# A change to a kernel

A Trainium2 kernel in raw Bass. Each change is traced through the code before it is run; then its result is given, and at the end why.

## The inputs

From the reference program:

~~~python
kernel_name = 'mk_gnn_preln_d4_gnn_r16_d17e28'
~~~

The reference program's inputs, by name, type and shape:

~~~text
x: float32 [6250, 128]
src: int32 [200000]
dst: int32 [200000]
edge_type_8: int32 [200000]
node_type_4: int32 [6250]
L0_gnn_W_k: float32 [4, 128, 128]
L0_gnn_W_q: float32 [4, 128, 128]
L0_gnn_W_v: float32 [4, 128, 128]
L0_gnn_W_pre: float32 [4, 128, 128]
L0_gnn_W_a: float32 [4, 128, 128]
L0_gnn_rel_att: float32 [4, 8, 32, 32]
L0_gnn_rel_msg: float32 [4, 8, 32, 32]
L0_gnn_rel_pri: float32 [4, 8]
L0_gnn_skip: float32 [4]
L1_gnn_ln1_g: float32 [128]
L1_gnn_ln1_b: float32 [128]
L1_gnn_W: float32 [128, 128]
L1_gnn_att_src: float32 [4, 32]
L1_gnn_att_dst: float32 [4, 32]
L1_gnn_gat_b: float32 [128]
L1_gnn_ln2_g: float32 [128]
L1_gnn_ln2_b: float32 [128]
L1_gnn_w1: float32 [128, 256]
L1_gnn_b1: float32 [256]
L1_gnn_w2: float32 [256, 128]
L1_gnn_b2: float32 [128]
L2_gnn_weight: float32 [128, 128]
L2_gnn_bias: float32 [128]
L3_gnn_Wq: float32 [128, 128]
L3_gnn_Wk: float32 [128, 128]
L3_gnn_Wv: float32 [128, 128]
L3_gnn_Wo: float32 [128, 128]
L3_gnn_bo: float32 [128]
L3_gnn_W1: float32 [256, 128]
L3_gnn_b1: float32 [256]
L3_gnn_W2: float32 [128, 256]
L3_gnn_b2: float32 [128]
L3_gnn_bn1_w: float32 [128]
L3_gnn_bn1_b: float32 [128]
L3_gnn_bn2_w: float32 [128]
L3_gnn_bn2_b: float32 [128]
~~~

## The kernel

This version passes the check below. Parts that the changes do not touch are left out, as marked.

~~~python
from contextlib import ExitStack, contextmanager
import numpy as np
import concourse.bass as bass
from concourse import mybir
ALU = mybir.AluOpType
ACT = mybir.ActivationFunctionType
AX = mybir.AxisListType
F32 = mybir.dt.float32
BF16 = mybir.dt.bfloat16
I32 = mybir.dt.int32
P = 128
N = 6250
NT = -(-N // P)
NP = NT * P
TAIL = N - (NT - 1) * P
E = 200000
G = 4
GE = G * P
NG = -(-E // GE)
NV = -(-(NG + NT - 1) // G) * G
VC = 4
VP = NV // VC
D = 128
R = 8
T = 4
BIG = 1e30
# ... lines 27 to 29 left out
def bcast(ap, shape):
    return ap.unsqueeze(len(ap.shape)).broadcast_to(shape)
class Phase:
    def __init__(self, nc, name, ctx):
        self.nc, self.name, self.ctx, self.sems = nc, name, ctx, []
    def sb(self, name, shape, dt=F32):
        return self.ctx.enter_context(self.nc.sbuf_tensor(f"{self.name}_{name}", shape, dt))
    def ps(self, name, shape, dt=F32):
        return self.ctx.enter_context(self.nc.psum_tensor(f"{self.name}_{name}", shape, dt))
    def sem(self, name):
        self.sems.append(self.nc.alloc_semaphore(f"{self.name}_{name}"))
        return self.sems[-1]
# ... lines 42 to 50 left out
        self.eng, self.sem, self.n = eng, sem, 0
# ... lines 52 to 62 left out
def known(t, least):
    return not isinstance(t, int) or t >= least
class LayerNorm:
# ... lines 66 to 70 left out
    def vector(self, nc, dve):
# ... lines 72 to 75 left out
        nc.vector.tensor_tensor(self.out, self.x, bcast(self.mean[:], shape), ALU.subtract).then_inc(self.centred, 1)
        dve.wait_ge(self.squared, 1)
        link(nc.vector.reduce_sum(self.var[:], self.square, AX.X))
        nc.vector.tensor_scalar(self.var[:], self.var[:], 1.0 / D, LN_EPS, ALU.mult, ALU.add).then_inc(self.var_ready, 1)
# ... lines 80 to 83 left out
        last = nc.vector.tensor_tensor(self.out, self.out, bcast(self.rstd[:], shape), ALU.mult)
        if self.gamma is not None:
            link(last)
            rows = [P, NT, D]
            link(nc.vector.tensor_tensor(self.out, self.out, self.gamma.unsqueeze(1).broadcast_to(rows), ALU.mult))
            last = nc.vector.tensor_tensor(self.out, self.out, self.beta.unsqueeze(1).broadcast_to(rows), ALU.add)
        last.then_inc(self.done, 1)
# ... lines 91 to 95 left out
def plan_visits(nc, c, edge, dram, res):
    with phase(nc, "plan") as p:
        ends_i, ends_b, ends_f = p.sb("ends_i", [1, 2, NG], I32), p.sb("ends_b", [1, 2, NG], I32), p.sb("ends_f", [1, 2, NG])
        ones_row = p.sb("ones_row", [1, P])
        blk_first, n_blocks, csum, base, ones_g, junk = (
            p.sb(n, [P, NG]) for n in ("blk_first", "n_blocks", "csum", "base", "ones_g", "junk"))
        vis, tv, bv, shift = (p.sb(n, [VP, VC]) for n in ("vis", "tv", "bv", "shift"))
        tvi, bvi = p.sb("tvi", [VP, VC], I32), p.sb("bvi", [VP, VC], I32)
        git = p.sb("git", [P, NG])
        dst_g, src_g, et_g = (p.sb(n, [VP, VC, GE], I32) for n in ("dst_g", "src_g", "et_g"))
# ... lines 106 to 112 stand in the diff
        n_hist = (NG + 1) * G
        loaded, rows_ready, spread, steps, plan_ready, idx_stored = (
            p.sem(n) for n in ("loaded", "rows_ready", "spread", "steps", "plan_ready", "idx_stored"))
        gathered = [p.sem(f"gathered{k}") for k in range(VC)]
        made, stored, turned, taken = (p.sem(n) for n in ("made", "stored", "turned", "taken"))
        block_row_in = p.sem("block_row_in")
        with nc.Block() as block:
            @block.sync
            def _(sp):
                sp.dma_start(ends_i[:], edge["ends"].rearrange("(o k) g -> o k g", o=1)).then_inc(loaded, 16)
                sp.dma_start(vis[:], c["visit_ids"]).then_inc(loaded, 16)
                sp.dma_start(git[:], c["group_ids"][:, 0:NG].broadcast_to([P, NG])).then_inc(loaded, 16)
                sp.dma_start(his[:, 0:n_hist], edge["src"].rearrange("g e -> (g e)").rearrange("(p j) -> p j", p=P)).then_inc(loaded, 16)
                sp.wait_ge(plan_ready, 1)
                with nc.allow_non_contiguous_dma(reason="a few hundred block numbers, once"):
                    sp.dma_start(dram["blocks"].rearrange("(c p) -> p c", c=VC), bvi[:]).then_inc(idx_stored, 16)
                sp.wait_ge(idx_stored, 16)
                sp.dma_start(res["blocks"][:], dram["blocks"].rearrange("(o v) -> o v", o=1)).then_inc(block_row_in, 16)
                for k in range(VC):
                    sp.wait_ge(made, k + 1)
                    sp.dma_start(dram["feat"][k * VP:(k + 1) * VP], feat[:, k % 2]).then_inc(stored, 16)
                    sp.dma_start(dram["flag"][k * VP:(k + 1) * VP], flag[:, k % 2]).then_inc(stored, 16)
# ... lines 135 to 137 left out
            def _(pool):
                pool.wait_ge(plan_ready, 1)
                for k in range(VC):
                    for out, tab in ((dst_g, "dst"), (src_g, "src"), (et_g, "et")):
                        pool.indirect_dma_start(out[:, k, :], None, edge[tab],
                                                bass.IndirectOffsetOnAxis(ap=tvi[:, k:k + 1], axis=0)).then_inc(gathered[k], 16)
            @block.tensor
            def _(pe):
# ... lines 146 to 148 left out
                for k in range(VC):
# ... lines 150 to 152 left out
                    for ps, rows in zip(ps_t, (ia, ib, last)):
                        for g in range(G):
                            mm = nc.tensor.transpose(ps[:, g, :], rows[:, k % 2, g * P:(g + 1) * P], c["ident"][0:VP, 0:VP])
                    mm.then_inc(turned, 1)
            @block.vector
            def _(dve):
# ... lines 159 to 168 left out
                link(nc.vector.tensor_copy(res["src_lo"][:, 0:n_hist], lo_i[:, 0:n_hist]))
                link(nc.vector.tensor_copy(res["src_hi"][:, 0:n_hist], hi_i[:, 0:n_hist]))
# ... lines 171 to 193 left out
                for k in range(VC):
# ... lines 195 to 205 left out
                    link(nc.vector.tensor_copy(feat[:, s, 2, :], dl[:]))
                    link(nc.vector.memset(feat[:, s, 3:5, :], 1.0))
                    link(nc.vector.tensor_tensor(last[:, s, 0:GE - 1], dst_g[:, k, 1:GE], dst_g[:, k, 0:GE - 1], ALU.not_equal))
                    link(nc.vector.tensor_scalar(flag[:, s, 1:GE], last[:, s, 0:GE - 1], -BIG, None, ALU.mult))
                    link(nc.vector.memset(flag[:, s, 0:1], -BIG))
                    link(nc.vector.memset(last[:, s, GE - 1:GE], 1.0))
                    link(nc.vector.tensor_copy(ib[:, s, :], src_g[:, k, :]))
                    link(nc.vector.tensor_scalar(ia[:, s, :], ib[:, s, :], float(R), None, ALU.mult))
                    nc.vector.tensor_tensor(ia[:, s, :], ia[:, s, :], et_g[:, k, :], ALU.add).then_inc(made, 1)
                    take(k)
def edge_pass(nc, name, c, dram, res, table, idx, width, heads, dot, softmax, acc, q=None, hist=None):
    hd = D // heads if heads else D
# ... lines 218 to 232 stand in the diff
        run = p.sb("run", [4, GE])
        marked = p.sb("marked", [P, G, 5])
        absent = p.sb("absent", [P, 1])
        turns = p.sb("turns", [1, 2])
        top = p.sb("top", [P, 4])
        drop, fade = p.sb("drop", [P, 2, 4]), p.sb("fade", [P, 2, 4])
        wv = p.sb("wv", [P, 2, G, aw])
        lo_hot, hi_hot = p.sb("lo_hot", [P, 2, G, P], BF16), p.sb("hi_hot", [P, 2, G, NT], BF16)
        ps_pick, ps_pick_t = p.ps("ps_pick", [P, GE]), p.ps("ps_pick_t", [P, GE])
        if dot:
            ps_q = [p.ps("ps_q0", [P, GE]), p.ps("ps_q1", [P, GE])]
        else:
            ps_hist = p.ps("ps_hist", [P, 512])
            ps_q = [p.ps("ps_q", [P, 512])] * 2
# ... lines 247 to 254 stand in the diff
         sum_done, faded, acc_done, one, hot_done, hist_done, top_kept, gate) = (p.sem(n) for n in (
            "squares", "pick_done", "pick_t_done", "q_done", "prod_done", "logit_done", "turn_done", "run_done",
            "back_done", "marked_done", "top_part", "absent_done", "top_done", "drop_done", "ref_done", "gap_part",
            "gap_done", "weight_done", "wv_done", "fade_done", "sum_done", "faded", "acc_done", "one", "hot_done",
            "hist_done", "top_kept", "gate"))
        def visits(eng, body, ahead):
            for i in range(-ahead, RING):
                body(i, i % RING, i // RING)
# ... lines 263 to 275 stand in the diff
        with nc.Block() as block:
            @block.sync
            def _(sp):
# ... lines 279 to 297 stand in the diff
                nc.gpsimd.memset(turns[:], 0.0).then_inc(one, 1)
                pool.wait_ge(one, 1)
# ... lines 300 to 315 stand in the diff
                if hist is not None:
# ... lines 317 to 413 stand in the diff
                                act.wait_ge(acc_done, u - 1)
                            nc.scalar.activation(fade[:, s % 2, :], drop[:, s % 2, :], ACT.Exp).then_inc(fade_done, 1)
                        act.wait_ge(gap_done, u + 1)
                        if known(u, 2):
                            act.wait_ge(sum_done, u - 1)
                        nc.scalar.activation(wv4[:, s % 2, :, :, hd], gap[:].rearrange("p (g h) -> p g h", g=G), ACT.Exp).then_inc(weight_done, 1)
                visits(act, body, 1)
            @block.vector
            def _(dve):
                if hist is not None:
# ... lines 424 to 441 stand in the diff
                        dve.wait_ge(logit_done, u)
                    if dot:
                        nc.vector.tensor_tensor(prod[:].rearrange("p (g d) -> p g d", g=G), rows[:, s, :, 0:D],
                                                ps_q[s % 2][:].rearrange("p (g d) -> p g d", g=G), ALU.mult).then_inc(prod_done, 1)
                    else:
                        nc.vector.tensor_tensor(prod[:, 0:4 * G].rearrange("p (g h) -> p g h", g=G),
# ... lines 448 to 462 stand in the diff
                    nc.vector.tensor_scalar(absent[:], ps_top[:, 4:5], BIG, -BIG, ALU.mult, ALU.add).then_inc(absent_done, 1)
                    dve.wait_ge(absent_done, u + 1)
                    if known(u, 1):
                        dve.wait_ge(top_kept, u)
                    nc.vector.scalar_tensor_tensor(top[:], ps_top[:, 0:4], absent[:, 0:1], kept, ALU.add, ALU.max).then_inc(top_done, 1)
                    dve.wait_ge(top_done, u + 1)
                    nc.vector.tensor_tensor(drop[:, s % 2, :], kept, top[:], ALU.subtract).then_inc(drop_done, 1)
# ... lines 470 to 476 stand in the diff
                        dve.wait_ge(gap_part, u + 1)
                        nc.vector.tensor_scalar(gap[:], gap[:], 0.0, None, ALU.min).then_inc(gap_done, 1)
                    else:
# ... lines 480 to 486 stand in the diff
                        dve.wait_ge(fade_done, u + 1)
                        if known(u, 1):
                            dve.wait_ge(acc_done, u)
                        nc.vector.tensor_tensor(blk.rearrange("p (h w) -> p h w", w=hw), blk.rearrange("p (h w) -> p h w", w=hw),
                                                bcast(fade[:, s % 2, :], [P, heads, hw]), ALU.mult).then_inc(faded, 1)
                        dve.wait_ge(faded, u + 1)
                    elif known(u, 1):
                        dve.wait_ge(acc_done, u)
# ... lines 495 to 501 stand in the diff
                            else rows[:, s].rearrange("p g (h w) -> p g h w", w=hw)[:, :, :, 0:hd])
# ... lines 503 to 509 stand in the diff
                        dve.wait_ge(hist_done, 1)
                    for g in range(G):
                        nc.vector.tensor_scalar(lo_hot[:, s % 2, g, :], c["iota_bf"][:, 0:P], res["src_lo"][:, bass.ds(u * G + g, 1)],
                                                None, ALU.is_equal)
                        ins = nc.vector.tensor_scalar(hi_hot[:, s % 2, g, :], c["iota_bf"][:, 0:NT],
# ... lines 515 to 539 stand in the diff
                    nc.vector.tensor_copy(hist, ps_hist[:, 0:NT]).then_inc(one, 1)
class TurnedRows:
    def __init__(self, p, nc, c, x, typed=None, tag=""):
        self.nc, self.c, self.x, self.typed = nc, c, x, typed
        self.n = T if typed is not None else 1
        self.staged_rows = p.sb(tag + "staged_rows", [P, 2, self.n, D])
        self.rows = p.sb(tag + "turned_rows", [P, 2, self.n, P])
        self.ps = p.ps(tag + "ps_turned", [P, self.n, P])
        self.staged, self.turned, self.copied, self.made = (
            p.sem(tag + n) for n in ("staged", "turned", "copied", "made"))
    def stage(self, pool, t, s):
# ... lines 551 to 555 left out
        else:
            shape = [P, T, D]
            kinds = self.typed[:, bass.ds(t, 1), :].rearrange("p t y -> p (t y)")
            self.nc.gpsimd.tensor_tensor(self.staged_rows[:, s], tile.broadcast_to(shape), bcast(kinds, shape),
                                         ALU.mult).then_inc(self.staged, 1)
    def turn(self, pe, t, s):
# ... lines 562 to 564 left out
        for y in range(self.n):
            mm = self.nc.tensor.transpose(self.ps[:, y, :], self.staged_rows[:, s, y, :], self.c["ident"])
        mm.then_inc(self.turned, 1)
# ... lines 568 to 586 left out
def typed_tables(nc, c, w, h, typed, q, dram):
    with phase(nc, "l0pre") as p:
# ... lines 589 to 601 left out
        with nc.Block() as block:
# ... lines 603 to 628 left out
            def _(pe):
                pe.wait_ge(loaded, 80)
                pe.wait_ge(scaled, 1)
                def body(t, s, turn):
# ... lines 633 to 638 left out
                    for i in range(2):
                        for y in range(T):
                            mm = nc.tensor.matmul(ps_kv[:, i, 0:P], wkv[:, y, i, :], tr.rows[:, s, y, :], start=y == 0, stop=y == T - 1)
                    mm.then_inc(kv_made, 1)
                    for y in range(T):
                        mm = nc.tensor.matmul(ps_qp[:, 0, :], tr.rows[:, s, y, :], wqp[:, y, :, :], start=y == 0, stop=y == T - 1)
# ... lines 645 to 649 left out
                    for i in range(2):
                        for half in range(2):
                            mm = nc.tensor.matmul(ps_rel[2 * i + half][:], kv_t[:, s, i, :], rel[:, i, 4 * half:4 * half + 4, :],
# ... lines 653 to 684 left out
                def body(t, s, turn):
                    dve.wait_ge(rel_made, t + 1)
                    if known(t, 2):
                        dve.wait_ge(stored[s], turn * 32)
                    for half in range(2):
                        ins = nc.vector.tensor_copy(out[:, s, 4 * half:4 * half + 4, 0, :], ps_rel[half][:])
                    ins.then_inc(rel_k, 1)
                node_tiles(dve, body)
def typed_output(nc, c, w, x, h, typed, acc, mix, dram):
    with phase(nc, "l0post") as p:
# ... lines 695 to 702 left out
        with nc.Block() as block:
# ... lines 704 to 718 left out
            def _(pe):
                def body(t, s, turn):
                    tr.turn(pe, t, s)
                    pe.wait_ge(tr.copied, t + 1)
                    if known(t, 2):
                        pe.wait_ge(done, t - 1)
                    for y in range(T):
                        mm = nc.tensor.matmul(ps_out[:, s, 0:D], tr.rows[:, s, y, :], wa[:, y, :], start=y == 0, stop=y == T - 1)
                    mm.then_inc(tr.made, 1)
# ... lines 728 to 749 left out
                def body(t, s, turn):
                    dve.wait_ge(tr.made, t + 1)
                    nc.vector.scalar_tensor_tensor(tile(x, t), ps_out[:, s, 0:D], alpha[:, bass.ds(t, 1)], tile(x, t),
                                                   ALU.mult, ALU.add).then_inc(done, 1)
# ... lines 754 to 781 left out
                def body(t, s, turn):
                    tr.turn(pe, t, s)
                    pe.wait_ge(tr.copied, t + 1)
                    if known(t, 2):
                        pe.wait_ge(done, t - 1)
                    nc.tensor.matmul(ps_out[:, s, 0:D], tr.rows[:, s, 0, :], wt[:], start=True, stop=True).then_inc(tr.made, 1)
# ... lines 788 to 791 left out
                def body(t, s, turn):
                    dve.wait_ge(tr.made, t + 1)
                    nc.vector.tensor_scalar(acc[:, bass.ds(t * 132, 132)].rearrange("p (h w) -> p h w", w=33)[:, :, 0:32],
                                            ps_out[:, s, 0:D].rearrange("p (h f) -> p h f", f=32), 1.0, None, ALU.mult).then_inc(done, 1)
# ... lines 796 to 812 left out
        bias = p.sb("bias", [P, D])
# ... lines 814 to 828 left out
def feed_forward(nc, name, c, w1, b1, w2, b2, func, x, into):
    with phase(nc, name) as p:
# ... lines 831 to 836 left out
        with nc.Block() as block:
# ... lines 838 to 847 left out
            def _(pe):
                pe.wait_ge(loaded, 64)
                def body(t, s, turn):
                    tr.turn(pe, t, s)
                    pe.wait_ge(tr.copied, t + 1)
                    if known(t, 1):
                        pe.wait_ge(hid_done, t)
                    for j in range(2):
                        mm = nc.tensor.matmul(ps_hid[:, j, 0:P], w1s[:, j * D:(j + 1) * D], tr.rows[:, s, 0, :], start=True, stop=True)
                    mm.then_inc(tr.made, 1)
                    pe.wait_ge(hid_done, t + 1)
                    if known(t, 2):
                        pe.wait_ge(done, t - 1)
                    for j in range(2):
                        mm = nc.tensor.matmul(ps_out[:, s, 0:D], hidden[:, s, j, :], w2s[:, j, :], start=j == 0, stop=j == 1)
                    mm.then_inc(out_made, 1)
# ... lines 864 to 867 left out
                def body(t, s, turn):
                    tr.copy(act, t, s)
                    act.wait_ge(tr.made, t + 1)
                    if known(t, 2):
                        act.wait_ge(out_made, t - 1)
                    for j in range(2):
                        ins = nc.scalar.activation(hidden[:, s, j, :], ps_hid[:, j, 0:P], func, bias=b1s[:, j:j + 1])
                    ins.then_inc(hid_done, 1)
# ... lines 876 to 881 left out
                def body(t, s, turn):
                    dve.wait_ge(out_made, t + 1)
                    nc.vector.tensor_tensor(tile(into, t), tile(into, t), ps_out[:, s, 0:D], ALU.add).then_inc(done, 1)
# ... lines 885 to 906 left out
def conv_output(nc, c, w, x, acc, g):
    with phase(nc, "l2post") as p:
        wt, bias, deg = p.sb("wt", [P, D]), p.sb("bias", [P, D]), p.sb("deg", [P, NT])
# ... lines 910 to 928 left out
                def body(t, s, turn):
                    tr.turn(pe, t, s)
                    pe.wait_ge(tr.copied, t + 1)
                    if known(t, 2):
                        pe.wait_ge(done, t - 1)
                    nc.tensor.matmul(ps_out[:, s, 0:D], tr.rows[:, s, 0, :], wt[:], start=True, stop=True).then_inc(tr.made, 1)
# ... lines 935 to 942 left out
                def body(t, s, turn):
                    dve.wait_ge(tr.made, t + 1)
                    nc.vector.scalar_tensor_tensor(tile(g, t), ps_out[:, s, 0:D], deg[:, bass.ds(t, 1)], bias[:],
                                                   ALU.mult, ALU.add).then_inc(done, 1)
# ... lines 947 to 971 left out
                def body(t, s, turn):
                    tr.copy(act, t, s)
                    act.wait_ge(kv_taken, t + 1)
                    nc.scalar.activation(tile(q, t), ps_out[s][:, 0:D], ACT.Copy, scale=0.25).then_inc(q_taken, 1)
# ... lines 976 to 982 left out
                def body(t, s, turn):
                    tr.turn(pe, t, s)
                    pe.wait_ge(tr.copied, t + 1)
                    if known(t, 2):
                        pe.wait_ge(q_taken, t - 1)
                        pe.wait_ge(kv_taken, t - 1)
                    nc.tensor.matmul(ps_out[s][:, 0:3 * D], tr.rows[:, s, 0, :], wt[:], start=True, stop=True).then_inc(tr.made, 1)
# ... lines 990 to 992 left out
                def body(t, s, turn):
                    dve.wait_ge(tr.made, t + 1)
                    if known(t, 2):
                        dve.wait_ge(stored[s], turn * 16)
                    nc.vector.tensor_copy(kv[:, s], ps_out[s][:, D:3 * D]).then_inc(kv_taken, 1)
                node_tiles(dve, body)
def attention_output(nc, c, w, h, acc, g, out):
    with phase(nc, "l3post") as p:
        wt, bias = p.sb("wt", [P, D]), p.sb("bias", [P, D])
# ... lines 1002 to 1020 left out
                def body(t, s, turn):
                    tr.turn(pe, t, s)
                    pe.wait_ge(tr.copied, t + 1)
                    if known(t, 2):
                        pe.wait_ge(done, t - 1)
                    nc.tensor.matmul(ps_out[:, s, 0:D], tr.rows[:, s, 0, :], wt[:], start=True, stop=True).then_inc(tr.made, 1)
# ... lines 1027 to 1037 left out
                def body(t, s, turn):
                    dve.wait_ge(tr.made, t + 1)
                    nc.vector.tensor_tensor(tile(out, t), tile(out, t), ps_out[:, s, 0:D], ALU.add).then_inc(done, 1)
                node_tiles(dve, body)
def batch_norm(nc, name, c, weight, bias, x, square, add_to=None):
    with phase(nc, name) as p:
        wr, br, mean, scale = (p.sb(n, [P, D]) for n in ("wr", "br", "mean", "scale"))
# ... lines 1045 to 1048 left out
        def rows(ap):
            return ap.unsqueeze(1).broadcast_to([P, NT, D])
        with nc.Block() as block:
# ... lines 1052 to 1066 left out
            def _(act):
# ... lines 1068 to 1070 left out
                nc.scalar.activation(scale[:], scale[:], ACT.Sqrt).then_inc(rooted, 1)
            @block.vector
            def _(dve):
# ... lines 1074 to 1076 left out
                nc.vector.tensor_tensor(x, x, rows(mean[:]), ALU.subtract).then_inc(centred, 1)
                dve.wait_ge(var_made, 1)
                nc.vector.tensor_scalar(scale[:], ps_var[:, 0:D], 1.0 / N, LN_EPS, ALU.mult, ALU.add).then_inc(var_ready, 1)
                dve.wait_ge(rooted, 1)
                link(nc.vector.reciprocal(scale[:], scale[:]))
                dve.wait_ge(loaded, 32)
                link(nc.vector.tensor_tensor(scale[:], scale[:], wr[:], ALU.mult))
                link(nc.vector.tensor_tensor(x, x, rows(scale[:]), ALU.mult))
                link(nc.vector.tensor_tensor(x, x, rows(br[:]), ALU.add))
                if add_to is not None:
                    link(nc.vector.tensor_tensor(add_to, add_to, x, ALU.add))
def graph_layers(nc, w, consts, out):
# ... lines 1089 to 1095 stand in the diff
        "conv": nc.dram_tensor("conv_rows", (NP, D + 1), F32).ap(),
        "kv": nc.dram_tensor("kv_rows", (NT, P, 2 * D), F32).ap(),
    }
    with ExitStack() as ctx:
        def sb(name, shape, dt=F32):
            return ctx.enter_context(nc.sbuf_tensor(name, shape, dt))
        x = sb("x", [P, NT, D])
        top, a_dst, out_deg = sb("top", [P, NT * 4]), sb("a_dst", [P, NT * 4]), sb("out_deg", [P, NT])
        typed, kinds = sb("typed", [P, NT, T]), sb("kinds", [P, NT], I32)
        ident, ones, ones_last = sb("ident", [P, P]), sb("ones", [P, P]), sb("ones_last", [P, P])
        col_f, col_feat = sb("col_f", [5, P]), sb("col_feat", [5, P], BF16)
        iota_f, iota_bf = sb("iota_f", [P, P]), sb("iota_bf", [P, P], BF16)
        res = {
# ... lines 1109 to 1115 stand in the diff
        with phase(nc, "load") as p:
            loaded, steps = p.sem("loaded"), p.sem("steps")
            with nc.Block() as block:
                @block.sync
                def _(sp):
                    sp.dma_start(x[:], w["x"]).then_inc(loaded, 16)
                    sp.dma_start(kinds[:], w["node_type_4"]).then_inc(loaded, 16)
                    sp.dma_start(ident[:], consts["ident"]).then_inc(loaded, 16)
                    sp.dma_start(col_f[:], consts["col_feat"]).then_inc(loaded, 16)
                    sp.dma_start(iota_f[:], consts["iota"].broadcast_to([P, P])).then_inc(loaded, 16)
# ... lines 1126 to 1195 left out
def for_rows(nc, name, gamma, beta, x, out, square, add=None):
# ... lines 1197 to 1252 left out
~~~

## The check

Each version is built for the chip and then run in the instruction-level simulator with its race detector on. The run must end, and the outputs must be finite and agree with the reference within bounds. A version can fail by a data race, a semaphore race, a deadlock, NaN or inf, wrong values, a read of memory that it has not written, or a refusal by the build. The simulator fills memory that was never written with NaN and refuses most reads of bytes that still belong to an earlier tile. The race detector takes semaphore waits and drains, with what follows from them, as order. Queue order serves between TensorE's matmuls and transposes, except in the row-tile case below; on another engine it does not order a compute instruction's write after an earlier compute instruction's read, whatever the distance. It also counts as data races, when nothing orders them, two engines on one PSUM bank and 32-partition quadrant, reads included; two matmuls from different row tiles of one tiling mode into one bank and quadrant; and two Pool instructions in which different Q7 cores both read or both write the same 16 partitions, the cores being counted from each operand's start partition. A wait on an engine's compute instruction covers its earlier compute instructions. Most reads of SBUF or PSUM bytes last written under another tensor's name are refused, padding included.

## Change 1, to the kernel above

~~~diff
--- before.py
+++ after.py
@@ -106,7 +106,8 @@
         dl = p.sb("dl", [VP, GE])
         sq, hi, lo = (p.sb(n, [VP, GE], I32) for n in ("sq", "hi", "lo"))
         feat = p.sb("feat", [VP, 2, 5, GE], BF16)
-        flag, last, ia, ib = (p.sb(n, [VP, 2, GE]) for n in ("flag", "last", "ia", "ib"))
+        last, ia, ib = (p.sb(n, [VP, 2, GE]) for n in ("last", "ia", "ib"))
+        flag = p.sb("flag", [VP, 2, GE], BF16)
         ps_first, ps_last = p.ps("ps_first", [P, 512]), p.ps("ps_last", [P, 512])
         ps_t = [p.ps(n, [P, G, VP]) for n in ("ps_ta", "ps_tb", "ps_tc")]
         lo_i, hi_i, his = p.sb("lo_i", [P, NG * G + G], I32), p.sb("hi_i", [P, NG * G + G], I32), p.sb("his", [P, NG * G + G], I32)
@@ -218,15 +219,16 @@
     hw = hd + 1
     aw = heads * hw if heads else D + 1
     weighted = heads > 0
-    RING = 4
+    RING = 8
+    SLOTS = 4
     with phase(nc, name) as p:
         rows = p.sb("rows", [P, RING, G, width])
         idx_r = p.sb("idx_r", [P, RING, G], I32)
-        feat_r = p.sb("feat_r", [5, RING, GE], BF16)
-        flag_r = p.sb("flag_r", [4, RING, GE])
-        last_r = p.sb("last_r", [P, RING, G])
-        pick = p.sb("pick", [P, RING, GE])
-        pick_t = p.sb("pick_t", [P, RING, GE])
+        feat_r = p.sb("feat_r", [5, SLOTS, GE], BF16)
+        flag_r = p.sb("flag_r", [4, SLOTS, GE], BF16)
+        last_r = p.sb("last_r", [P, SLOTS, G])
+        pick = p.sb("pick", [P, SLOTS, GE])
+        pick_t = p.sb("pick_t", [P, SLOTS, GE])
         prod = p.sb("prod", [P, GE])
         logit = p.sb("logit", [P, 2, G * max(heads, 1)])
         gap = p.sb("gap", [P, G * max(heads, 1)])
@@ -247,8 +249,8 @@
         ps_turn, ps_back = p.ps("ps_turn", [4, GE]), p.ps("ps_back", [P, 2, 256])
         ps_top, ps_sum = p.ps("ps_top", [P, 512]), p.ps("ps_sum", [P, 512])
         idx_in = [p.sem(f"idx_in{k}") for k in range(RING)]
-        feat_in = [p.sem(f"feat_in{k}") for k in range(RING)]
-        seg_in = [p.sem(f"seg_in{k}") for k in range(RING)]
+        feat_in = [p.sem(f"feat_in{k}") for k in range(SLOTS)]
+        seg_in = [p.sem(f"seg_in{k}") for k in range(SLOTS)]
         rows_in = [p.sem(f"rows_in{k}") for k in range(RING)]
         (squares, pick_done, pick_t_done, q_done, prod_done, logit_done, turn_done, run_done, back_done, marked_done,
          top_part, absent_done, top_done, drop_done, ref_done, gap_part, gap_done, weight_done, wv_done, fade_done,
@@ -263,13 +265,16 @@
             with eng.Fori(1, NV // RING - 1) as it:
                 for k in range(RING):
                     body(it * RING + k, k, it)
-            for i in range(NV - RING, NV + 2):
+            for i in range(NV - RING, NV + 3):
                 body(i, i % RING, i // RING)
         def at(i, k, it, d):
             if isinstance(i, int):
-                u = i + d
-                return (u, u % RING, u // RING) if 0 <= u < NV else None
-            return i + d, (k + d) % RING, it + (k + d) // RING
+                if not 0 <= i + d < NV:
+                    return None
+                u, s, t = i + d, (i + d) % RING, (i + d) // RING
+            else:
+                u, s, t = i + d, (k + d) % RING, it + (k + d) // RING
+            return u, s, t, s % SLOTS, t * (RING // SLOTS) + s // SLOTS
         def block_of(eng, u):
             return eng.value_load(res["blocks"][0:1, bass.ds(u, 1)], min_val=0, max_val=NT - 1)
         wv4 = wv[:].rearrange("p s g (h w) -> p s g h w", w=hw) if weighted else None
@@ -279,19 +284,19 @@
                 def body(i, k, it):
                     if (v := at(i, k, it, 0)) is None:
                         return
-                    u, k, it = v
+                    u, s, t, s4, t4 = v
                     if known(u, RING):
-                        sp.wait_ge(rows_in[k], it * 64)
-                    sp.dma_start(idx_r[:, k, :], idx[:, bass.ds(u, 1), :].rearrange("p v g -> p (v g)")).then_inc(idx_in[k], 16)
-                    if known(u, RING):
-                        sp.wait_ge(squares, u - (RING - 1))
-                    sp.dma_start(feat_r[:, k, :], dram["feat"][bass.ds(u, 1)].rearrange("v f e -> (v f) e")).then_inc(feat_in[k], 16)
+                        sp.wait_ge(rows_in[s], t * 64)
+                    sp.dma_start(idx_r[:, s, :], idx[:, bass.ds(u, 1), :].rearrange("p v g -> p (v g)")).then_inc(idx_in[s], 16)
+                    if known(u, SLOTS):
+                        sp.wait_ge(squares, u - (SLOTS - 1))
+                    sp.dma_start(feat_r[:, s4, :], dram["feat"][bass.ds(u, 1)].rearrange("v f e -> (v f) e")).then_inc(feat_in[s4], 16)
                     if softmax:
-                        if known(u, RING):
-                            sp.wait_ge(run_done, u - (RING - 1))
-                            sp.wait_ge(marked_done, u - (RING - 1))
-                        sp.dma_start(flag_r[:, k, :], dram["flag"][bass.ds(u, 1), :].broadcast_to([4, GE])).then_inc(seg_in[k], 16)
-                        sp.dma_start(last_r[:, k, :], res["last"][:, bass.ds(u, 1), :].rearrange("p v g -> p (v g)")).then_inc(seg_in[k], 16)
+                        if known(u, SLOTS):
+                            sp.wait_ge(run_done, u - (SLOTS - 1))
+                            sp.wait_ge(marked_done, u - (SLOTS - 1))
+                        sp.dma_start(flag_r[:, s4, :], dram["flag"][bass.ds(u, 1), :].broadcast_to([4, GE])).then_inc(seg_in[s4], 16)
+                        sp.dma_start(last_r[:, s4, :], res["last"][:, bass.ds(u, 1), :].rearrange("p v g -> p (v g)")).then_inc(seg_in[s4], 16)
                 visits(sp, body, 0)
             @block.gpsimd
             def _(pool):
@@ -300,16 +305,16 @@
                 def body(i, k, it):
                     if (v := at(i, k, it, 0)) is None:
                         return
-                    u, k, it = v
-                    pool.wait_ge(idx_in[k], it * 16 + 16)
+                    u, s, t, _, _ = v
+                    pool.wait_ge(idx_in[s], t * 16 + 16)
                     if known(u, RING):
                         pool.wait_ge(wv_done if weighted else sum_done, u - (RING - 1))
                     if known(u, 1):
                         pool.wait_ge(gate, u)
                     nc.gpsimd.tensor_tensor(turns[:, 0:1], turns[:, 1:2], turns[:, 1:2], ALU.add).then_inc(gate, 1)
                     for g in range(G):
-                        pool.indirect_dma_start(rows[:, k, g, :], None, table,
-                                                bass.IndirectOffsetOnAxis(ap=idx_r[:, k, g:g + 1], axis=0)).then_inc(rows_in[k], 16)
+                        pool.indirect_dma_start(rows[:, s, g, :], None, table,
+                                                bass.IndirectOffsetOnAxis(ap=idx_r[:, s, g:g + 1], axis=0)).then_inc(rows_in[s], 16)
                 visits(pool, body, 0)
             @block.tensor
             def _(pe):
@@ -317,97 +322,115 @@
                     pe.wait_ge(hot_done, 1)
                     nc.tensor.matmul(ps_hist[:, 0:NT], lo_hot[:, 0, 0, :], hi_hot[:, 0, 0, :], start=True, stop=False,
                                      skip_group_check=True).then_inc(hist_done, 1)
-                def body(i, k, it):
-                    if v := at(i, k, it, -2):
-                        u, s, t = v
-                        if weighted:
-                            pe.wait_ge(wv_done, u + 1)
-                        else:
-                            pe.wait_ge(rows_in[s], t * 64 + 64)
-                            pe.wait_ge(pick_done, u + 1)
+                def squares_and_back(new, old):
+                    if old:
+                        u = old[0]
+                        pe.wait_ge(run_done, u + 1)
                         if known(u, 1):
-                            pe.wait_ge(acc_done, u)
-                        for g in range(G):
-                            rhs = wv[:, s % 2, g, :] if weighted else rows[:, s, g, :]
-                            mm = nc.tensor.matmul(ps_sum[:, 0:aw], pick[:, s, g * P:(g + 1) * P], rhs,
-                                                  start=g == 0, stop=g == G - 1)
-                        mm.then_inc(sum_done, 1)
-                    if v := at(i, k, it, 1):
-                        u, s, t = v
-                        pe.wait_ge(feat_in[s], t * 16 + 16)
+                            pe.wait_ge(marked_done, u)
+                    if new:
+                        u, s, t, s4, t4 = new
+                        pe.wait_ge(feat_in[s4], t4 * 16 + 16)
                         if known(u, 1):
                             if weighted:
                                 pe.wait_ge(pick_t_done, u)
                             pe.wait_ge(pick_done, u)
                         if weighted:
-                            nc.tensor.matmul(ps_pick_t[:], c["col_feat"], feat_r[:, s, :], start=True, stop=True)
+                            nc.tensor.matmul(ps_pick_t[:], c["col_feat"], feat_r[:, s4, :], start=True, stop=True)
                         for g in range(G):
-                            mm = nc.tensor.matmul(ps_pick[:, g * P:(g + 1) * P], feat_r[:, s, g * P:(g + 1) * P],
+                            mm = nc.tensor.matmul(ps_pick[:, g * P:(g + 1) * P], feat_r[:, s4, g * P:(g + 1) * P],
                                                   c["col_feat"], start=True, stop=True)
                         mm.then_inc(squares, 1)
-                    if softmax and (v := at(i, k, it, -1)):
-                        u, s, t = v
-                        pe.wait_ge(run_done, u + 1)
-                        if known(u, 1):
-                            pe.wait_ge(marked_done, u)
+                    if old:
                         for g in range(G):
-                            mm = nc.tensor.matmul(ps_back[:, 0, g * 4:(g + 1) * 4], run[:, g * P:(g + 1) * P], c["ident"][0:4, 0:4],
-                                                  start=True, stop=True)
+                            mm = nc.tensor.transpose(ps_back[:, 0, g * 4:(g + 1) * 4], run[:, g * P:(g + 1) * P], c["ident"][0:4, 0:4])
                         mm.then_inc(back_done, 1)
-                        pe.wait_ge(marked_done, u + 1)
-                        if known(u, 1):
-                            pe.wait_ge(top_done, u)
-                        for g in range(G):
-                            mm = nc.tensor.matmul(ps_top[:, 0:5], pick[:, s, g * P:(g + 1) * P], marked[:, g, :],
-                                                  start=g == 0, stop=g == G - 1)
-                        mm.then_inc(top_part, 1)
-                        pe.wait_ge(top_done, u + 1)
-                        if known(u, 1):
-                            pe.wait_ge(gap_part, u)
-                        for g in range(G):
-                            mm = nc.tensor.matmul(ps_back[:, 1, g * 4:(g + 1) * 4], pick_t[:, s, g * P:(g + 1) * P], top[:],
-                                                  start=True, stop=True)
-                        mm.then_inc(ref_done, 1)
-                    if hist is not None and (v := at(i, k, it, -1)):
-                        u, s, t = v
-                        pe.wait_ge(hot_done, u + 2)
-                        for g in range(G):
-                            mm = nc.tensor.matmul(ps_hist[:, 0:NT], lo_hot[:, s % 2, g, :], hi_hot[:, s % 2, g, :],
-                                                  start=False, stop=False, skip_group_check=True)
-                        mm.then_inc(hist_done, 1)
-                    if softmax and (v := at(i, k, it, 0)):
-                        u, s, t = v
-                        pe.wait_ge(logit_done, u + 1)
-                        if known(u, 1):
-                            pe.wait_ge(run_done, u)
-                        for g in range(G):
-                            mm = nc.tensor.transpose(ps_turn[:, g * P:(g + 1) * P], logit[:, s % 2, g * 4:(g + 1) * 4], c["ident"])
-                        mm.then_inc(turn_done, 1)
-                    if weighted and (v := at(i, k, it, 1)):
-                        u, s, t = v
-                        b = block_of(pe, u)
-                        qw = D if dot else 4
-                        pe.wait_ge(pick_t_done, u + 1)
-                        if known(u, len(set(map(id, ps_q)))):
-                            pe.wait_ge(prod_done, u + 1 - len(set(map(id, ps_q))))
-                        for g in range(G):
-                            mm = nc.tensor.matmul(ps_q[s % 2][:, g * qw:(g + 1) * qw], pick_t[:, s, g * P:(g + 1) * P],
-                                                  q[:, bass.ds(b * qw, qw)], start=True, stop=True)
-                        mm.then_inc(q_done, 1)
+                def spread_max(v):
+                    u, s, t, s4, t4 = v
+                    pe.wait_ge(top_done, u + 1)
+                    if known(u, 1):
+                        pe.wait_ge(gap_part, u)
+                    for g in range(G):
+                        mm = nc.tensor.matmul(ps_back[:, 1, g * 4:(g + 1) * 4], pick_t[:, s4, g * P:(g + 1) * P], top[:],
+                                              start=True, stop=True)
+                    mm.then_inc(ref_done, 1)
+                def spread_q(v):
+                    u, s, t, s4, t4 = v
+                    b = block_of(pe, u)
+                    qw = D if dot else 4
+                    pe.wait_ge(pick_t_done, u + 1)
+                    if known(u, 2 if dot else 1):
+                        pe.wait_ge(prod_done, u - 1 if dot else u)
+                    for g in range(G):
+                        mm = nc.tensor.matmul(ps_q[s % 2][:, g * qw:(g + 1) * qw], pick_t[:, s4, g * P:(g + 1) * P],
+                                              q[:, bass.ds(b * qw, qw)], start=True, stop=True)
+                    mm.then_inc(q_done, 1)
+                def turn_logits(v):
+                    u, s, t, s4, t4 = v
+                    pe.wait_ge(logit_done, u + 1)
+                    if known(u, 1):
+                        pe.wait_ge(run_done, u)
+                    for g in range(G):
+                        mm = nc.tensor.transpose(ps_turn[:, g * P:(g + 1) * P], logit[:, s % 2, g * 4:(g + 1) * 4], c["ident"])
+                    mm.then_inc(turn_done, 1)
+                def sum_rows(v):
+                    u, s, t, s4, t4 = v
+                    if weighted:
+                        pe.wait_ge(wv_done, u + 1)
+                    else:
+                        pe.wait_ge(rows_in[s], t * 64 + 64)
+                        pe.wait_ge(pick_done, u + 1)
+                    if known(u, 1):
+                        pe.wait_ge(acc_done, u)
+                    for g in range(G):
+                        rhs = wv[:, s % 2, g, :] if weighted else rows[:, s, g, :]
+                        mm = nc.tensor.matmul(ps_sum[:, 0:aw], pick[:, s4, g * P:(g + 1) * P], rhs, start=g == 0, stop=g == G - 1)
+                    mm.then_inc(sum_done, 1)
+                def block_max(v):
+                    u, s, t, s4, t4 = v
+                    pe.wait_ge(marked_done, u + 1)
+                    if known(u, 1):
+                        pe.wait_ge(top_done, u)
+                    for g in range(G):
+                        mm = nc.tensor.matmul(ps_top[:, 0:5], pick[:, s4, g * P:(g + 1) * P], marked[:, g, :],
+                                              start=g == 0, stop=g == G - 1)
+                    mm.then_inc(top_part, 1)
+                def count_sources(v):
+                    u, s, t, s4, t4 = v
+                    pe.wait_ge(hot_done, u + 2)
+                    for g in range(G):
+                        mm = nc.tensor.matmul(ps_hist[:, 0:NT], lo_hot[:, s % 2, g, :], hi_hot[:, s % 2, g, :],
+                                              start=False, stop=False, skip_group_check=True)
+                    mm.then_inc(hist_done, 1)
+                def body(i, k, it):
+                    after, now, before, earlier = (at(i, k, it, d) for d in (1, 0, -1, -2))
+                    squares_and_back(after, before if softmax else None)
+                    if softmax and earlier:
+                        spread_max(earlier)
+                    if hist is not None and before:
+                        count_sources(before)
+                    if weighted and after:
+                        spread_q(after)
+                    if softmax and now:
+                        turn_logits(now)
+                    if earlier:
+                        sum_rows(earlier)
+                    if softmax and before:
+                        block_max(before)
                 visits(pe, body, 1)
             @block.scalar
             def _(act):
                 def body(i, k, it):
                     if v := at(i, k, it, 1):
-                        u, s, t = v
+                        u, s, t, s4, t4 = v
                         act.wait_ge(squares, u + 1)
-                        if known(u, RING):
-                            act.wait_ge(sum_done, u - (RING - 1))
+                        if known(u, SLOTS):
+                            act.wait_ge(sum_done, u - (SLOTS - 1))
                         if weighted:
-                            nc.scalar.activation(pick_t[:, s, :], ps_pick_t[:], ACT.Relu, bias=1.0, scale=-1.0).then_inc(pick_t_done, 1)
-                        nc.scalar.activation(pick[:, s, :], ps_pick[:], ACT.Relu, bias=1.0, scale=-1.0).then_inc(pick_done, 1)
-                    if weighted and (v := at(i, k, it, -1)):
-                        u, s, t = v
+                            nc.scalar.activation(pick_t[:, s4, :], ps_pick_t[:], ACT.Relu, bias=1.0, scale=-1.0).then_inc(pick_t_done, 1)
+                        nc.scalar.activation(pick[:, s4, :], ps_pick[:], ACT.Relu, bias=1.0, scale=-1.0).then_inc(pick_done, 1)
+                    if weighted and (v := at(i, k, it, -2)):
+                        u, s, t, s4, t4 = v
                         if softmax:
                             act.wait_ge(drop_done, u + 1)
                             if known(u, 2):
@@ -424,18 +447,18 @@
                     nc.vector.memset(lo_hot[:, 0, 0, :], 0.0)
                     nc.vector.memset(hi_hot[:, 0, 0, :], 0.0).then_inc(hot_done, 1)
                 def running_max(v):
-                    u, s, t = v
-                    dve.wait_ge(seg_in[s], t * 32 + 32)
+                    u, s, t, s4, t4 = v
+                    dve.wait_ge(seg_in[s4], t4 * 32 + 32)
                     dve.wait_ge(turn_done, u + 1)
-                    nc.vector.tensor_tensor_scan(run[:], flag_r[:, s, :], ps_turn[:], -BIG, ALU.add, ALU.max).then_inc(run_done, 1)
+                    nc.vector.tensor_tensor_scan(run[:], flag_r[:, s4, :], ps_turn[:], -BIG, ALU.add, ALU.max).then_inc(run_done, 1)
                 def mark_last(v):
-                    u, s, t = v
+                    u, s, t, s4, t4 = v
                     dve.wait_ge(back_done, u + 1)
                     nc.vector.tensor_tensor(marked[:, :, 0:4], ps_back[:, 0, 0:4 * G].rearrange("p (g h) -> p g h", g=G),
-                                            bcast(last_r[:, s, :], [P, G, 4]), ALU.mult)
-                    nc.vector.tensor_copy(marked[:, :, 4], last_r[:, s, :]).then_inc(marked_done, 1)
+                                            bcast(last_r[:, s4, :], [P, G, 4]), ALU.mult)
+                    nc.vector.tensor_copy(marked[:, :, 4], last_r[:, s4, :]).then_inc(marked_done, 1)
                 def logits_a(v):
-                    u, s, t = v
+                    u, s, t, s4, t4 = v
                     dve.wait_ge(rows_in[s], t * 64 + 64)
                     dve.wait_ge(q_done, u + 1)
                     if known(u, 1):
@@ -448,15 +471,17 @@
                                                 rows[:, s].rearrange("p g (h w) -> p g h w", w=hw)[:, :, :, hd],
                                                 ps_q[0][:, 0:4 * G].rearrange("p (g h) -> p g h", g=G), ALU.add).then_inc(prod_done, 1)
                 def logits_b(v):
-                    u, s, t = v
+                    u, s, t, s4, t4 = v
                     dve.wait_ge(prod_done, u + 1)
+                    if known(u, 2):
+                        dve.wait_ge(gap_done, u - 1)
                     if dot:
                         nc.vector.reduce_sum(logit[:, s % 2, :], prod[:].rearrange("p (k d) -> p k d", d=hd), AX.X).then_inc(logit_done, 1)
                     else:
                         nc.vector.scalar_tensor_tensor(logit[:, s % 2, :], prod[:, 0:4 * G], SLOPE, prod[:, 0:4 * G],
                                                        ALU.mult, ALU.max).then_inc(logit_done, 1)
                 def raise_max(v):
-                    u, s, t = v
+                    u, s, t, s4, t4 = v
                     b = block_of(dve, u)
                     kept = res["top"][:, bass.ds(b * 4, 4)]
                     dve.wait_ge(top_part, u + 1)
@@ -470,7 +495,7 @@
                     dve.wait_ge(drop_done, u + 1)
                     nc.vector.tensor_scalar(kept, top[:], 1.0, None, ALU.mult).then_inc(top_kept, 1)
                 def gaps(v):
-                    u, s, t = v
+                    u, s, t, s4, t4 = v
                     if softmax:
                         dve.wait_ge(ref_done, u + 1)
                         nc.vector.tensor_tensor(gap[:], logit[:, s % 2, :], ps_back[:, 1, 0:4 * G], ALU.subtract).then_inc(gap_part, 1)
@@ -480,7 +505,7 @@
                         dve.wait_ge(logit_done, u + 1)
                         nc.vector.tensor_scalar(gap[:], logit[:, s % 2, :], -5.0, 5.0, ALU.max, ALU.min).then_inc(gap_done, 1)
                 def add_sums(v):
-                    u, s, t = v
+                    u, s, t, s4, t4 = v
                     b = block_of(dve, u)
                     blk = acc[:, bass.ds(b * aw, aw)]
                     if softmax:
@@ -495,7 +520,7 @@
                     dve.wait_ge(sum_done, u + 1)
                     nc.vector.tensor_tensor(blk, blk, ps_sum[:, 0:aw], ALU.add).then_inc(acc_done, 1)
                 def weigh(v):
-                    u, s, t = v
+                    u, s, t, s4, t4 = v
                     dve.wait_ge(weight_done, u + 1)
                     w = s % 2
                     vals = (rows[:, s, :, D:2 * D].rearrange("p g (h d) -> p g h d", d=hd) if dot
@@ -503,7 +528,7 @@
                     nc.vector.tensor_tensor(wv4[:, w, :, :, 0:hd], vals, bcast(wv4[:, w, :, :, hd], [P, G, heads, hd]),
                                             ALU.mult).then_inc(wv_done, 1)
                 def digits(v):
-                    u, s, t = v
+                    u, s, t, s4, t4 = v
                     if known(u, 2):
                         dve.wait_ge(hist_done, u)
                     elif u == 0:
@@ -515,25 +540,25 @@
                                                       res["src_hi"][:, bass.ds(u * G + g, 1)], None, ALU.is_equal)
                     ins.then_inc(hot_done, 1)
                 def body(i, k, it):
-                    now, before, earlier = at(i, k, it, 0), at(i, k, it, -1), at(i, k, it, -2)
+                    now, before, earlier, oldest = (at(i, k, it, d) for d in (0, -1, -2, -3))
                     if softmax and before:
                         running_max(before)
+                    if softmax and earlier:
+                        raise_max(earlier)
                     if hist is not None and now:
                         digits(now)
+                    if weighted and now:
+                        logits_a(now)
+                    if weighted and earlier:
+                        gaps(earlier)
+                    if weighted and now:
+                        logits_b(now)
+                    if oldest:
+                        add_sums(oldest)
+                    if weighted and earlier:
+                        weigh(earlier)
                     if softmax and before:
                         mark_last(before)
-                    if weighted and now:
-                        logits_a(now)
-                    if softmax and before:
-                        raise_max(before)
-                    if weighted and now:
-                        logits_b(now)
-                    if weighted and before:
-                        gaps(before)
-                    if earlier:
-                        add_sums(earlier)
-                    if weighted and before:
-                        weigh(before)
                 visits(dve, body, 0)
                 if hist is not None:
                     dve.wait_ge(hist_done, NV + 1)
@@ -1089,7 +1114,7 @@
     dram = {
         "blocks": nc.dram_tensor("visit_blocks", (NV,), I32).ap(),
         "feat": nc.dram_tensor("visit_features", (NV, 5, GE), BF16).ap(),
-        "flag": nc.dram_tensor("visit_flags", (NV, GE), F32).ap(),
+        "flag": nc.dram_tensor("visit_flags", (NV, GE), BF16).ap(),
         "kv_typed": nc.dram_tensor("kv_typed", (NT, P, R * 2 * D), F32).ap(),
         "pre": nc.dram_tensor("pre_rows", (P, NT, D), F32).ap(),
         "gat": nc.dram_tensor("gat_rows", (NP, 132), F32).ap(),
@@ -1109,7 +1134,7 @@
             "blocks": sb("block_row", [1, NV], I32), "top": top,
             "idx_typed": sb("idx_typed", [P, NV, G], I32), "idx_src": sb("idx_src", [P, NV, G], I32),
             "last": sb("last_cols", [P, NV, G]),
-            "src_lo": sb("src_lo", [P, NV * G]), "src_hi": sb("src_hi", [P, NV * G]),
+            "src_lo": sb("src_lo", [P, NV * G], BF16), "src_hi": sb("src_hi", [P, NV * G], BF16),
         }
         c = {"ident": ident[:], "col_feat": col_feat[:], "iota_bf": iota_bf[:], "ones": ones[:], "ones_last": ones_last[:],
              "visit_ids": consts["visit_ids"], "group_ids": consts["group_ids"]}
~~~

### Trace

1. The diff, hunk by hunk.
   - Plan: `flag` becomes BF16.
   - Edge buffers: `RING` 4→8 for `rows` and `idx_r`; a new `SLOTS = 4` for `feat_r`, `flag_r` (now BF16), `last_r`, `pick`, `pick_t`.
   - Semaphores: `feat_in`, `seg_in` have 4 each, `idx_in`, `rows_in` 8 each.
   - `visits` tail goes to NV+3; `at` returns five values.
   - sp and pool: waits re-indexed.
   - TensorE: split into functions, reordered; back step uses `transpose`; `spread_max` moved one visit later, `block_max` to the end.
   - ScalarE: weights moved from d=-1 to d=-2.
   - VectorE: a `gap_done` wait is added; `raise_max`, `gaps`, `weigh` move to i-2, `add_sums` to i-3, `mark_last` to the end.
   - DRAM flag, `src_lo`, `src_hi` become BF16.

2. Loop counts. NG = 391, NT = 49, NV = 440, and 440/8 = 55 exactly. The prologue runs i = -1..7, the Fori 1..53 gives 8..431, the tail 432..442. VectorE at 442 does `add_sums(439)`; TensorE at 441 does `sum_rows(439)`. With it=1, k=0, d=-3: s = 5, t = 0, s4 = 1, t4 = 1; u = 5 gives 5%4 = 1 and 5//4 = 1. In the Fori u is at least 5 at d=-3, and every `known` threshold there is met (8 occurs only at d=0). The indices agree.

3. Dtypes. `flag` holds 0 or -1e30, which bf16 rounds to a finite number near -1e30; `flag + state` from -BIG stays near -2e30 at worst, and the max takes the logit. Both ends of the flag DMAs are BF16, so there is no cast on SP. `src_lo` is at most 127 and `src_hi` at most 48 in valid entries, exact in bf16. Is a BF16 pointer scalar legal in `tensor_scalar(..., res["src_lo"][...], None, ALU.is_equal)`? The Trainium skill, on the Vector engine's scalar operands, says a [P,1] operand of any 1-, 2- or 4-byte dtype is converted on load. Legal. Its padding writers are left out and write by that same name's handle.

4. Input slots. At u = 8, sp waits `rows_in[0] >= 64`, so the gathers of visit 0 have read `idx_r[:,0]`. Pool waits `wv_done >= 1`, so `weigh(0)`, the last reader of those rows, is done; unweighted, `sum_done >= 1` serves. At u = 4, `squares >= 1`, `run_done >= 1`, `marked_done >= 1` free feat, flag and last slot 0. PE waits `feat_in[0] >= 32`, VectorE `seg_in[0] >= 64`: t4 = 1 in both. Each next-round increment follows the consumer that already waited, so no count mixes rounds.

5. `pick` slots. ScalarE for u = i+1 waits `sum_done >= u-3`, that is sums through i-3. Those sums follow, in PE order, `block_max(i-3)` (body i-2) and `spread_max(i-3)` (earlier in body i-1). All readers of the old slot are covered.

6. Can the new order deadlock? Body i on PE needs:
   - `run_done` for i-1: first thing on VectorE in body i, needing `turn(i-1)` of PE body i-1.
   - `top_done` for i-2: `raise_max` needs `block_max(i-2)` of PE body i-1.
   - `prod_done`, non-dot: `logits_a(i)`, needing `q_done(i)` of body i-1.
   - `logit_done(i)`: after `gaps(i-2)`, needing `ref_done(i-2)`, issued earlier in this PE body.
   - `wv_done` for i-2: ScalarE's weights need `gap_done(i-2)` and `drop_done(i-2)`, both earlier in VectorE body i, and `sum_done >= i-3`.
   - `acc_done >= i-2`: `add_sums(i-3)` needs `sum_rows(i-3)` of body i-1.
   - `marked_done` for i-1: needs `back_done(i-1)`, early in this PE body.
   No edge points forward. First trips: body 0 turns visit 0, body 1 does back(0), `block_max(0)`, body 2 `raise_max(0)`, `spread_max(0)`, `sum_rows(0)`. In the tail at 441, `top_done` for 439 needs `block_max(439)` from body 440.

7. `ps_back` is [P,2,256] fp32, 2 KiB, one bank for both halves. Can PE meet a VectorE read there? Back(i-1) first waits `marked_done >= i-1`, from `mark_last(i-2)`, which follows `gaps(i-3)` on VectorE. `spread_max(i-2)` waits `top_done` for i-2, later than `mark_last(i-2)`. `mark_last(i-1)` reads half 0 after `spread_max(i-2)` may have started; but `gaps(i-2)` earlier in that VectorE body waited `ref_done`, so the write has ended. For i = 1 there is no `spread_max`. Ordered throughout.

8. The transpose `run[4,128]` to `[128,4]` with `ident[0:4,0:4]`, fp32 in and out, has the plan's form `c["ident"][0:VP, 0:VP]`. Its interleaving with K=5 squares uses other banks, all rows starting at partition 0, so no differing row tiles.

9. Single buffers on VectorE.
   - `logit[s%2]` at i: gaps(i-2) read it; `dve.wait_ge(gap_done, u - 1)` gives i-1 completions, covering it. PE's turn(i-2) was covered by `turn_done` in `running_max(i-2)`.
   - `gap`: ScalarE read i-3; `weigh(i-3)` waited `weight_done`.
   - `marked`: PE read i-2; `raise_max(i-2)` waited `top_part`.
   - `run`: `mark_last(i-2)` waited `back_done`.
   - `top`: PE read for i-3; `gaps(i-3)` waited `ref_done`.
   - `ps_top`: `block_max(i-1)` waits `top_done >= i-1`.

10. `drop` and `fade`, two slots. `raise_max(i-2)` overwrites drop of i-4; `add_sums(i-4)` in body i-1 waited its `fade_done`. ScalarE's fade(i-2) waits `acc_done >= i-3`, covering `add_sums(i-4)`. `wv`: `sum_done >= u-1` covers sum(u-2), and `weigh` inherits that through `weight_done`. The order raise, fade, multiply, add keeps the softmax rescaling right.

11. Histogram: `hot_done` is 1 + digits, `count_sources(u)` waits u+2; digits(u) waits `hist_done >= u`, i.e. counts through u-2. Final 441 is met.

12. Space. `rows` at width 256 grows from 16,384 to 32,768 bytes; `flag_r` gives back 4,096, `src_lo` and `src_hi` 3,520 each. Net about +5.3 KiB. Several node-wide tensors are in left-out lines, so the total cannot be formed. PSUM names are unchanged.

13. Forecast: no fault found. The riskiest new access is `mark_last(i-1)` reading the bank `spread_max(i-2)` writes, closed by `dve.wait_ge(ref_done, u + 1)` in `gaps`. What remains is a build refusal over space or the bf16 scalar. A pass is expected.

Verdict before the run: it passes the check (chance of passing: 80 in 100).

### Result

The version passed the check.

## Why change 1 passed

A near version failed with a data race:

~~~text
RaceCondition: Single-core race (core 0)
WRITE(edges3_logit) without proper synchronization with prior op READ(edges3_logit) which is DVE instruction #16848, but this WRITE is only synchronized with DVE instructions through #16847.
Prior Instruction I-14769 : DVE TensorScalarPtr wait:S[edges3_logit_done]>=1 out=[dt.float32@edges3_gap_set:[[32, 128], [1, 32]]] in=[dt.float32@edges3_logit_set:[[64, 128], [1, 32]], -5, 5] op0=AluOpType.max reverse0=False op1=AluOpType.min reverse1=False apply_transpose=False is_tensor_scalar_addr=False is_scalar_tensor_tensor=False is_tensor_tensor_scan=False negate_second_output=False  update:S[edges3_gap_done]++1
[cut]
~~~

From that version to this one:

~~~diff
--- before.py
+++ after.py
@@ -474,4 +474,6 @@
                     u, s, t, s4, t4 = v
                     dve.wait_ge(prod_done, u + 1)
+                    if known(u, 2):
+                        dve.wait_ge(gap_done, u - 1)
                     if dot:
                         nc.vector.reduce_sum(logit[:, s % 2, :], prod[:].rearrange("p (k d) -> p k d", d=hd), AX.X).then_inc(logit_done, 1)
~~~

`logit` has two slots, so `logits_b(u)` overwrites the slot that `gaps(u-2)` reads. The new VectorE body issues `logits_a(now)`, `gaps(earlier)`, `logits_b(now)`, so that read stands directly in front of the write. The deciding rule is the check's: queue order on VectorE does not order a write after an earlier read.

With softmax, `gaps` itself waits on `gap_part`. The clamp branch, with -5.0 and 5.0, has no such wait. There `prod_done` covers only through `logits_a(u)`, queued before the clamp. The near version's message fits: the clamp, waiting `edges3_logit_done` >= 1 (so `gaps(0)`), is DVE instruction #16848, while the write is synchronized only through #16847. The writer is likely `logits_b(2)`, and #16847 likely the multiply of `logits_a(2)`.

`dve.wait_ge(gap_done, u - 1)` closes this: at u = 2 it asks for one completion, `gaps(0)`, and in general u - 1 completions cover `gaps(0)` to `gaps(u-2)`. Before the change, `gaps(u-2)` and `weigh(u-2)` ran one body earlier. The `weight_done` wait in `weigh`, which follows ScalarE's wait on `gap_done`, stood between read and write.

The trace in hindsight. The forecast was right. Step 9 decided it: it named `gaps(i-2)` as the slot's reader and counted the `gap_done` wait at i-1 completions, though it did not say that only the clamp branch needs it. Step 12 is false in "Net about +5.3 KiB": 16,384 for `rows` plus 64 for `idx_r`, less 4,096 and 7,040, is 5,312 bytes, 5.19 KiB. Step 12's total and step 3's padding writers rest on left-out lines. The pass settles both of step 13's doubts for the build and the simulator, space and the bf16 scalar; the chip was not run.

To carry over. When a software pipeline is reordered on VectorE, recheck each two-slot buffer in every branch: a wait that formerly stood between the old slot's read and the new write may now come after both.
